# A change to a kernel

A Trainium2 kernel in raw Bass. Each change is traced through the code before it is run; then its result is given, and at the end why.

## The inputs

From the reference program:

~~~python
kernel_name = 'mk_adj_preln_d2_adj_r2_26a72e'
_drawn_inputs = setup_inputs
def setup_inputs(seed: int=0):
    np.random.seed(seed)
    _w = jnp.asarray
    def _rec_inputs():
        import jax
        import jax.numpy as jnp
        _gk = jax.random.key(seed)
        x = -0.000929 + 1 * jax.random.normal(jax.random.fold_in(_gk, 1), (8192, 128), jnp.float32)
        _a = jax.random.bernoulli(jax.random.fold_in(_gk, 2), 0.00195312, (8192, 8192))
        _a = jnp.logical_or(_a, jnp.swapaxes(_a, -1, -2))
        _a = jnp.logical_or(_a, jnp.eye(8192, dtype=bool))
        adj = _a.astype(jnp.int32)
        return (x, adj)
    x, adj = _rec_inputs()
    def _L0_gnn_setup():
        import jax, jax.numpy as jnp
        import numpy as np
        N = 4096
        IN = 128
        OUT = 128
        THR = 0.0001
        ALPHA = 0.2
        NEG = -1000000000.0
        key = jax.random.key(seed)
        k1, k2, k3, k4 = jax.random.split(key, 4)
        inp = jax.random.normal(k1, (N, IN), jnp.float32)
        W = jax.random.normal(k2, (IN, OUT), jnp.float32) * (1.414 * np.sqrt(2.0 / (IN + OUT)))
        a = jax.random.normal(k3, (2 * OUT, 1), jnp.float32) * (1.414 * np.sqrt(2.0 / (2 * OUT + 1)))
        adj = jax.random.randint(k4, (N, N), 0, 2, jnp.int32)
        return {'input': inp, 'W': W, 'a': a, 'adj': adj, 'M': N}
    _L0_gnn_all = _L0_gnn_setup()
    _L0_gnn_in = {k: v for k, v in _L0_gnn_all.items() if k in ('W', 'a')}
    del _L0_gnn_all
    def _L1_gnn_setup():
        import jax, jax.numpy as jnp
        import numpy as np
        ALPHA = 0.2
        NEG_INF = -9000000000000000.0
        key = jax.random.key(seed)
        k1, k2, k3, k4 = jax.random.split(key, 4)
        N, F_IN, F_OUT = (4096, 128, 128)
        h = jax.random.normal(k1, (N, F_IN), dtype=jnp.float32)
        adj = jax.random.randint(k2, (N, N), 0, 2, dtype=jnp.int32)
        W = jax.random.normal(k3, (F_IN, F_OUT), dtype=jnp.float32) * (1.414 / np.sqrt(F_IN))
        a = jax.random.normal(k4, (2 * F_OUT, 1), dtype=jnp.float32) * (1.414 / np.sqrt(2 * F_OUT))
        return {'h': h, 'adj': adj, 'W': W, 'a': a}
    _L1_gnn_all = _L1_gnn_setup()
    _L1_gnn_in = {k: v for k, v in _L1_gnn_all.items() if k in ('W', 'a')}
    del _L1_gnn_all
    return {'x': x, 'adj': adj, 'L0_gnn_W': _L0_gnn_in['W'], 'L0_gnn_a': _L0_gnn_in['a'], 'L1_gnn_W': _L1_gnn_in['W'], 'L1_gnn_a': _L1_gnn_in['a']}
def setup_inputs(seed=0):
    import zlib
    import numpy as np
    out = dict(_drawn_inputs(seed))
    spreads = {}
    factors = {'L1_gnn_a': 8.0}
    for name, (base, spread) in spreads.items():
        noise = np.random.default_rng([zlib.crc32(name.encode()), seed]).standard_normal(out[name].shape)
        drawn = base * np.exp(spread * noise) if base else spread * noise
        out[name] = jnp.asarray(drawn.astype(out[name].dtype))
    for name, factor in factors.items():
        out[name] = (out[name] * factor).astype(out[name].dtype)
    return out
~~~

## The kernel

This version passes the check below. Parts that the changes do not touch are left out, as marked.

~~~python
from contextlib import ExitStack
import concourse.bass as bass
from concourse import mybir
ALU = mybir.AluOpType
ACT = mybir.ActivationFunctionType
AX = mybir.AxisListType
F32 = mybir.dt.float32
BF16 = mybir.dt.bfloat16
U8 = mybir.dt.uint8
U16 = mybir.dt.uint16
I32 = mybir.dt.int32
N = 8192
F = 128
P = 128
T = N // P
FZ = F + 1
ALPHA = 0.2
THR = 1e-4
EPS = 1e-5
CH = 2048
NC = N // CH
SLOTS = 2
BP = P // 4
ADJS = 3
ACCS = 3
UJ = 8
U = T // UJ
UC = U // NC
Q = 16
QT = T // Q
QN = QT * P
XP = 4
UN = 6
LEAD = 4
LOOPS = (T - LEAD) // UN
G = 8
GW = G * P
NG = T // G
BK = 4
HALVES = 2
COLS = 2
LC = N // BK // COLS
CT = T // COLS
SBT = 8
SUBS = CT // SBT
NSUB = T // SBT
PIECES = HALVES * BK * BK
NA = 6
ER = 5
RING = 4
FOLDS = 8
CB = CH // P
STEEP = 200.0
FAST_SPREAD = 85.0
SHIFT = 30.0
MARGIN = 0.01
SMALL = 1e-30
NEVER = 1e30
def kernel_program(nc, x, adj, W0, a0, W1, a1, out):
    ctx = ExitStack()
    def sb(name, shape, dt=F32):
        return ctx.enter_context(nc.sbuf_tensor(name, shape, dt))
    def ps(name, cols):
        return ctx.enter_context(nc.psum_tensor(name, [P, cols], F32))
    sems = {}
    def sem(name):
        if name not in sems:
            sems[name] = ctx.enter_context(nc.semaphore(name))
        return sems[name]
    with ctx:
        arena = sb("arena", [P, 5 * N])
        def part(start, size):
            return arena[:, start:start + size]
        d_row = part(0, N)
        r_row = part(N, N)
        row2 = r_row
        weights = [part((2 + i) * N, N) for i in range(SLOTS)]
        adj_buf = [part(4 * N + i * CH, CH).bitcast(I32) for i in range(ADJS)]
        wT = [part(4 * N + ADJS * CH + i * UJ * P, UJ * P) for i in range(2)]
        h_all = sb("h_all", [P, T, FZ])
        half_step = sb("half_step", [P, 1])
        ident = sb("ident", [P, P])
        ones = sb("ones", [P, P])
        a_three = sb("a_three", [P, 3])
        rows_of = sb("rows_of", [P, BK, P])
        cnt = [sb(f"cnt{i}", [P, BK, G, COLS]) for i in range(2)]
        quarter_counts = sb("quarter_counts", [P, BK, G])
        inv = sb("inv", [P, G])
        fl = sb("fl", [P, G])
        mean_row = sb("mean_row", [P, F])
        sd_col = sb("sd_col", [P, T, 3])
        D_col = sb("D_col", [P, T])
        rho_col = sb("rho_col", [P, T])
        r_col = sb("r_col", [P, T])
        low_exp = sb("low_exp", [P, 2])
        at_risk = sb("at_risk", [P, T])
        path = sb("path", [P, 2], I32)
        path_f = sb("path_f", [P, 2])
        lin = sb("lin", [P, T])
        top = sb("top", [P, 1])
        low = sb("low", [P, 1])
        base = sb("base", [P, 1])
        exp_bias = sb("exp_bias", [P, 2])
        flag = sb("flag", [P, 3])
        edges_kept = sb("edges_kept", [P, 1])
        z_part = sb("z_part", [P, SLOTS, NC])
        cnt_part = sb("cnt_part", [P, SLOTS, NC])
        v_part = sb("v_part", [P, NC])
        v_top = sb("v_top", [P, 4])
        neg_m = sb("neg_m", [P, SLOTS])
        z_sum = sb("z_sum", [P, UN])
        n_edges = sb("n_edges", [P, UN])
        theta = sb("theta", [P, UN])
        scale = sb("scale", [P, UN])
        empty = sb("empty", [P, UN])
        x_res = sb("x_res", [P, ACCS, F])
        h_res = sb("h_res", [P, ACCS, F])
        y = sb("y", [P, F])
        y_exp = sb("y_exp", [P, F])
        rest = sb("rest", [P, F])
        x_out = sb("x_out", [P, ACCS, F])
        psum = ps("psum", 8 * 512)
        def bank(i, banks=1):
            return psum[:, i * 512:(i + banks) * 512]
        turn = [bank(0, 2), bank(2, 2)]
        acc = [bank(4 + i) for i in range(ACCS)]
        spare = bank(7)
        x_mid = nc.dram_tensor("x_mid", [N, F], F32, kind="Internal").ap()
        h_mid = nc.dram_tensor("h_mid", [N, F], F32, kind="Internal").ap()
        r_mid = nc.dram_tensor("r_mid", [1, N], F32, kind="Internal").ap()
        d_mid = nc.dram_tensor("d_mid", [1, N], F32, kind="Internal").ap()
        edgesT = nc.dram_tensor("edgesT", [NG * NSUB, P, SBT * GW], U8, kind="Internal").ap()
        packs = [part(h * CT * P, CT * P) for h in range(HALVES)]
        pack_bytes = [w.bitcast(U8).rearrange("p (m a j k) -> p k a m j", a=BK, j=BP, k=BK) for w in packs]
        edges = part(2 * N, ER * SBT * GW // 4)
        edge_words = edges.rearrange("p (s b h i) -> p s h b i", s=ER, b=SBT, h=HALVES)
        edge_bytes = edges.bitcast(U8).rearrange("p (s b n k) -> p s b k n", s=ER, b=SBT, k=BK)
        edge_blocks = edges.bitcast(U8).rearrange("p (s w) -> p s w", s=ER)
        adj_in = [part(4 * N - (NA - i) * LC, LC).bitcast(I32) for i in range(NA)]
        assert 2 * N + ER * SBT * GW // 4 <= 4 * N - NA * LC
        adj_in_loaded = [sem(f"adj_in_loaded{i}") for i in range(NA)]
        masked = sem("masked")
        turned = sem("edges_turned")
        edges_stored = [sem(f"edges_stored{i}") for i in range(ER)]
        adj_pieces = adj.rearrange("(a t i) (b c n) -> t a c b i n", a=BK, i=BP, b=BK, c=COLS)
        def rows_in(ap):
            return ap.rearrange("(b t j) f -> b j t f", b=BK, j=BP)
        def each_quarter():
            return [(b, slice(b * BP, (b + 1) * BP)) for b in range(BK)]
        def piece(n):
            g, r = n // (COLS * PIECES), n % (COLS * PIECES)
            c, r = r // PIECES, r % PIECES
            h, k, a = r // (BK * BK), r // BK % BK, r % BK
            return g, c, h, k, a
        def load_piece(sp, n):
            g, c, h, k, a = piece(n)
            if n >= NA:
                sp.wait_ge(masked, n - NA + 1)
            sp.dma_start(adj_in[n % NA], adj_pieces[g * G + 2 * k + h, a, c])\
                .then_inc(adj_in_loaded[n % NA], 16)
        def mask_piece(act, n):
            g, c, h, k, a = piece(n)
            act.wait_ge(adj_in_loaded[n % NA], 16 * (n // NA + 1))
            if n >= PIECES and k == 0 and a == 0:
                act.wait_ge(turned, turn_number(n // PIECES - 1, h, SUBS - 1))
            nc.scalar.activation(pack_bytes[h][:, k, a], adj_in[n % NA].rearrange("p (m j) -> p m j", j=BP),
                                 ACT.Sigmoid, bias=half_step[:, 0:1], scale=STEEP,
                                 accum_out=cnt[g % 2][:, a, 2 * k + h, c:c + 1]).then_inc(masked, 1)
        def turn_number(chunk, h, s):
            return chunk * HALVES * SUBS + h * SUBS + s + 1
        def turn_edges(dve, chunk, h, s):
            block = chunk * SUBS + s
            if s == 0:
                dve.wait_ge(masked, chunk * PIECES + (h + 1) * BK * BK)
            if block >= ER and h == 0:
                dve.wait_ge(edges_stored[block % ER], 16 * (block // ER))
            nc.vector.transpose(edge_words[:, block % ER, h],
                                packs[h][:, s * SBT * P:(s + 1) * SBT * P].rearrange("p (b i) -> p b i", b=SBT))\
                .then_inc(turned, 1)
        def constants():
            made = sem("constants_made")
            with nc.Block() as block:
                @block.gpsimd
                def _(pool):
                    nc.gpsimd.memset(ident[:], 0.0).then_inc(made, 1)
                    pool.wait_ge(made, 1)
                    nc.gpsimd.affine_select(out=ident[:], in_=ident[:], compare_op=ALU.not_equal, fill=1.0,
                                            base=0, pattern=[[-1, P]], channel_multiplier=1).then_inc(made, 1)
                    pool.wait_ge(made, 2)
                    nc.gpsimd.memset(rows_of[:], 0.0).then_inc(made, 1)
                    pool.wait_ge(made, 3)
                    for a in range(BK):
                        for b in range(BK):
                            q = slice(b * BP, (b + 1) * BP)
                            nc.gpsimd.tensor_copy(rows_of[q, a, a * BP:(a + 1) * BP], ident[q, q])
                @block.vector
                def _(dve):
                    nc.vector.memset(ones[:], 1.0)
                    nc.vector.memset(a_three[:, 2:3], 1.0)
                    nc.vector.memset(half_step[:], -STEEP / 2)
        def prepare(layer, x_in, W_in, a_in):
            first = layer == 0
            x_all = part(N, N).rearrange("p (t f) -> p t f", f=F)
            hn = x_all
            at = 4 * N
            hnT = [part(at + i * QN, QN) for i in range(2)]
            at += 2 * QN
            st = part(at, 6 * T).rearrange("p (t k) -> p t k", k=6)
            at += 6 * T
            mean, var, std, rstd, tmp, d_valid, invalid = [part(at + i * T, T) for i in range(7)]
            at += 7 * T
            W_ext = part(at, F + 3)
            at += F + 4
            WT = part(at, P)
            at += P
            d_rows, r_rows = [part(at + i * P, P) for i in range(2)]
            at += 2 * P
            mean_cols = part(at, P)
            at += P
            extremes = part(at, 3)
            extreme = part(at + 4, 1)
            extreme_diag = part(at + 8, 3)
            hn_sum = part(at + 12, 1)
            hn_sums = part(at + 16, Q)
            at += 16 + Q
            assert at <= 5 * N
            hn_ps = [bank(i) for i in range(2)]
            h_ps = [bank(2 + 2 * i, 2).rearrange("p (t c) -> p t c", c=256)[:, :, 0:F + 3] for i in range(2)]
            ps_a, ps_b = bank(6), bank(7)
            x_view = x_in.rearrange("(t p) f -> p t f", p=P)
            h_view = h_mid.rearrange("(t p) f -> p t f", p=P)
            n = "prep_"
            def wait(eng, sm, per_layer, value):
                eng.wait_ge(sm, layer * per_layer + value)
            x_loaded = [sem(n + f"x_loaded{i}") for i in range(XP)]
            w_loaded = sem(n + "w_loaded")
            chain = sem(n + f"vector_chain{layer}")
            W_turned = sem(n + "W_turned")
            WT_ready = sem(n + "WT_ready")
            Wa_done = sem(n + "Wa_done")
            W_ext_ready = sem(n + "W_ext_ready")
            var_ready = sem(n + "var_ready")
            std_ready = sem(n + "std_ready")
            hn_ready = sem(n + "hn_ready")
            hn_turned = sem(n + "hn_turned")
            hnT_ready = sem(n + "hnT_ready")
            h_done = sem(n + "h_done")
            h_kept = sem(n + "h_kept")
            extremes_ready = sem(n + "extremes_ready")
            extremes_turned = sem(n + "extremes_turned")
            extreme_ready = sem(n + "extreme_ready")
            extreme_spread = sem(n + "extreme_spread")
            d_valid_ready = sem(n + "d_valid_ready")
            d_turned = sem(n + "d_turned")
            lin_ready = sem(n + "lin_ready")
            r_ready = sem(n + "r_ready")
            r_turned = sem(n + "r_turned")
            rows_ready = sem(n + "rows_ready")
            mean_ready = sem(n + "mean_ready")
            mean_done = sem(n + "mean_done")
            h_stored = sem(n + "h_stored")
            rows_stored = sem(n + "rows_stored")
            TQ = T // XP
            with nc.Block() as block:
                @block.sync
                def _(sp):
                    sp.dma_start(W_ext[:, 0:F], W_in).then_inc(w_loaded, 16)
                    sp.dma_start(a_three[:, 0:1], a_in[0:F, :]).then_inc(w_loaded, 16)
                    sp.dma_start(a_three[:, 1:2], a_in[F:2 * F, :]).then_inc(w_loaded, 16)
                    for i in range(XP):
                        c = slice(i * TQ, (i + 1) * TQ)
                        if first:
                            for b, rows in each_quarter():
                                sp.dma_start(x_all[rows, c, :], rows_in(x_in)[b, :, c, :]).then_inc(x_loaded[i], 16)
                            load_piece(sp, i)
                        else:
                            sp.dma_start(x_all[:, c, :], x_view[:, c, :]).then_inc(x_loaded[i], 16)
                    if first:
                        for m in range(XP, 2 * NA):
                            load_piece(sp, m)
                        for q in range(Q):
                            wait(sp, h_kept, 2 * Q, 2 * (q + 1))
                            sp.dma_start(h_view[:, q * QT:(q + 1) * QT, :], h_all[:, q * QT:(q + 1) * QT, 0:F])\
                                .then_inc(h_stored, 16)
                            for m in range(2 * NA + 2 * q, min(2 * NA + 2 * q + 2, PIECES + NA)):
                                load_piece(sp, m)
                    wait(sp, rows_ready, 2, 1)
                    sp.dma_start(d_mid.rearrange("o (b t j) -> (o t) b j", b=BK, j=BP),
                                 d_rows[0:T, :].rearrange("t (b j) -> t b j", b=BK)).then_inc(rows_stored, 16)
                    wait(sp, rows_ready, 2, 2)
                    sp.dma_start(r_mid.rearrange("o (t p) -> (o t) p", p=P), r_rows[0:T, :]).then_inc(rows_stored, 16)
                    wait(sp, rows_stored, 32, 32)
                    if first:
                        sp.wait_ge(h_stored, 16 * Q)
                @block.vector
                def _(dve):
                    links = [0]
                    def link(ins):
                        links[0] += 1
                        ins.then_inc(chain, 1)
                        dve.wait_ge(chain, links[0])
                    def variance(i):
                        wait(dve, x_loaded[i], 16 * BK, 16 * BK if first else 16)
                        c = slice(i * TQ, (i + 1) * TQ)
                        for t in range(i * TQ, (i + 1) * TQ):
                            last = nc.vector.bn_stats(st[:, t, :], x_all[:, t, :])
                        link(last)
                        nc.vector.tensor_tensor(mean[:, c], st[:, c, 1], st[:, c, 4], ALU.add)
                        nc.vector.tensor_tensor(tmp[:, c], st[:, c, 1], st[:, c, 4], ALU.subtract)
                        link(nc.vector.tensor_tensor(var[:, c], st[:, c, 2], st[:, c, 5], ALU.add))
                        nc.vector.tensor_scalar(mean[:, c], mean[:, c], 0.5, None, ALU.mult)
                        link(nc.vector.tensor_tensor(tmp[:, c], tmp[:, c], tmp[:, c], ALU.mult))
                        link(nc.vector.scalar_tensor_tensor(var[:, c], tmp[:, c], F / 4.0, var[:, c],
                                                            ALU.mult, ALU.add))
                        nc.vector.tensor_scalar(var[:, c], var[:, c], 1.0 / F, EPS, ALU.mult, ALU.add)\
                            .then_inc(var_ready, 1)
                    def inverse(i):
                        c = slice(i * TQ, (i + 1) * TQ)
                        wait(dve, std_ready, XP, i + 1)
                        link(nc.vector.reciprocal(rstd[:, c], std[:, c]))
                        link(nc.vector.tensor_tensor(tmp[:, c], rstd[:, c], rstd[:, c], ALU.mult))
                        link(nc.vector.tensor_tensor(tmp[:, c], tmp[:, c], var[:, c], ALU.mult))
                        link(nc.vector.tensor_scalar(tmp[:, c], tmp[:, c], -0.5, 1.5, ALU.mult, ALU.add))
                        link(nc.vector.tensor_tensor(rstd[:, c], rstd[:, c], tmp[:, c], ALU.mult))
                    def normalise(q):
                        for t in range(q * QT, (q + 1) * QT):
                            last = nc.vector.tensor_scalar(hn[:, t, :], x_all[:, t, :], mean[:, t:t + 1],
                                                           rstd[:, t:t + 1], ALU.subtract, ALU.mult)
                        last.then_inc(hn_ready, 1)
                    wait(dve, W_turned, 1, 1)
                    nc.vector.tensor_copy(WT, ps_a[:, 0:P]).then_inc(WT_ready, 1)
                    wait(dve, Wa_done, 1, 1)
                    nc.vector.tensor_copy(W_ext[:, F:F + 3], ps_b[:, 0:3]).then_inc(W_ext_ready, 1)
                    variance(0)
                    for i in range(XP):
                        if i < XP - 1:
                            variance(i + 1)
                        inverse(i)
                        for q in range(i * Q // XP, (i + 1) * Q // XP):
                            normalise(q)
                    if first:
                        for h in range(HALVES):
                            for s in range(SUBS):
                                turn_edges(dve, 0, h, s)
                    wait(dve, h_kept, 2 * Q, 2 * Q)
                    d = sd_col[:, :, 1]
                    nc.vector.tensor_reduce(extremes[:, 0:1], d, AX.X, ALU.max)
                    if first:
                        nc.vector.tensor_scalar(invalid, sd_col[:, :, 2], 0.0, None, ALU.is_equal)
                    else:
                        nc.vector.tensor_scalar(invalid, d, 0.0, None, ALU.mult)
                    link(nc.vector.tensor_reduce(extremes[:, 1:2], d, AX.X, ALU.min))
                    nc.vector.tensor_scalar(extremes[:, 1:2], extremes[:, 1:2], -1.0, None, ALU.mult)
                    nc.vector.tensor_reduce(extremes[:, 2:3], invalid, AX.X, ALU.max).then_inc(extremes_ready, 1)
                    nc.vector.scalar_tensor_tensor(d_valid, invalid, -NEVER, d, ALU.mult, ALU.add)\
                        .then_inc(d_valid_ready, 1)
                    wait(dve, extremes_turned, 1, 1)
                    link(nc.vector.tensor_reduce(extreme[0:3, :], ps_a[0:3, 0:P], AX.X, ALU.max))
                    nc.vector.tensor_scalar(extreme_diag[0:3, :], ident[0:3, 0:3], extreme[0:3, 0:1], None, ALU.mult)\
                        .then_inc(extreme_ready, 1)
                    wait(dve, extreme_spread, 1, 1)
                    nc.vector.tensor_copy(top[:], ps_b[:, 0:1])
                    nc.vector.tensor_copy(flag[:, 1:2], ps_b[:, 2:3])
                    link(nc.vector.tensor_scalar(low[:], ps_b[:, 1:2], -1.0, None, ALU.mult))
                    nc.vector.tensor_scalar(base[:], low[:], -1.0, None, ALU.add)
                    nc.vector.tensor_scalar(exp_bias[:, 0:1], top[:], -ALPHA, SHIFT, ALU.mult, ALU.add)
                    nc.vector.tensor_scalar(exp_bias[:, 1:2], top[:], ALPHA - 1.0, None, ALU.mult)
                    nc.vector.tensor_scalar(lin[:], sd_col[:, :, 0], top[:, 0:1], 0.0, ALU.add, ALU.max)\
                        .then_inc(lin_ready, 1)
                    wait(dve, d_turned, 1, 1)
                    nc.vector.tensor_copy(d_rows[0:T, :], ps_a[0:T, 0:P]).then_inc(rows_ready, 1)
                    link(nc.vector.tensor_tensor(flag[:, 0:1], top[:], low[:], ALU.subtract))
                    link(nc.vector.tensor_scalar(flag[:, 2:3], flag[:, 0:1], FAST_SPREAD, None, ALU.is_gt))
                    link(nc.vector.tensor_tensor(flag[:, 2:3], flag[:, 2:3], flag[:, 1:2], ALU.max))
                    if first:
                        nc.vector.tensor_copy(edges_kept[:], flag[:, 2:3])
                        link(nc.vector.tensor_copy(path_f[:, 0:1], flag[:, 2:3]))
                    else:
                        link(nc.vector.tensor_tensor(path_f[:, 1:2], flag[:, 2:3], edges_kept[:], ALU.max))
                    nc.vector.tensor_copy(path[:, layer:layer + 1], path_f[:, layer:layer + 1])
                    wait(dve, r_turned, 1, 1)
                    nc.vector.tensor_copy(r_rows[0:T, :], ps_b[0:T, 0:P]).then_inc(rows_ready, 1)
                    if not first:
                        wait(dve, hnT_ready, Q, Q)
                        link(nc.vector.tensor_reduce(hn_sum, hn_sums, AX.X, ALU.add))
                        nc.vector.tensor_scalar(mean_cols, ones[:], hn_sum, 1.0 / N, ALU.mult, ALU.mult)\
                            .then_inc(mean_ready, 1)
                        dve.wait_ge(mean_done, 1)
                        nc.vector.tensor_copy(mean_row[:], hn_ps[0][:, 0:F])
                @block.scalar
                def _(act):
                    def deviation(i):
                        c = slice(i * TQ, (i + 1) * TQ)
                        wait(act, var_ready, XP, i + 1)
                        nc.scalar.activation(std[:, c], var[:, c], ACT.Sqrt).then_inc(std_ready, 1)
                    def keep(q):
                        tiles = slice(q * QT, (q + 1) * QT)
                        wait(act, h_done, Q, q + 1)
                        nc.scalar.activation(h_all[:, tiles, 0:F], h_ps[q % 2][:, :, 0:F], ACT.Identity)\
                            .then_inc(h_kept, 1)
                        nc.scalar.activation(sd_col[:, tiles, :], h_ps[q % 2][:, :, F:F + 3], ACT.Identity)\
                            .then_inc(h_kept, 1)
                    if first:
                        for m in range(NA):
                            mask_piece(act, m)
                    deviation(0)
                    for q in range(Q):
                        if q % (Q // XP) == 0 and q // (Q // XP) < XP - 1:
                            deviation(q // (Q // XP) + 1)
                        wait(act, hn_turned, Q, q + 1)
                        nc.scalar.activation(hnT[q % 2], hn_ps[q % 2], ACT.Relu, accum_out=hn_sums[:, q:q + 1])\
                            .then_inc(hnT_ready, 1)
                        if first:
                            for m in range(NA + 2 * q, min(NA + 2 * q + 2, PIECES)):
                                mask_piece(act, m)
                        if q >= 1:
                            keep(q - 1)
                    keep(Q - 1)
                    wait(act, lin_ready, 1, 1)
                    nc.scalar.activation(r_col[:], lin[:], ACT.Exp, scale=ALPHA - 1.0).then_inc(r_ready, 1)
                    nc.scalar.activation(D_col[:], sd_col[:, :, 1], ACT.Exp, scale=ALPHA, bias=exp_bias[:, 0:1])
                    nc.scalar.activation(rho_col[:], sd_col[:, :, 1], ACT.Exp, scale=1.0 - ALPHA, bias=exp_bias[:, 1:2])
                    nc.scalar.activation(low_exp[:, 0:1], low[:], ACT.Exp, scale=ALPHA, bias=exp_bias[:, 0:1])
                    nc.scalar.activation(low_exp[:, 1:2], low[:], ACT.Exp, scale=1.0 - ALPHA, bias=exp_bias[:, 1:2])
                @block.tensor
                def _(pe):
                    def turn_hn(q):
                        wait(pe, hn_ready, Q, q + 1)
                        if q >= 2:
                            wait(pe, hnT_ready, Q, q - 1)
                        for i in range(QT):
                            last = nc.tensor.transpose(hn_ps[q % 2][:, i * P:(i + 1) * P], hn[:, q * QT + i, :], ident[:])
                        last.then_inc(hn_turned, 1)
                    def products(q):
                        wait(pe, hnT_ready, Q, q + 1)
                        if q >= 2:
                            wait(pe, h_kept, 2 * Q, 2 * (q - 1))
                        for i in range(QT):
                            last = nc.tensor.matmul(h_ps[q % 2][:, i, :], hnT[q % 2][:, i * P:(i + 1) * P],
                                                    W_ext, start=True, stop=True)
                        last.then_inc(h_done, 1)
                    wait(pe, w_loaded, 48, 48)
                    nc.tensor.transpose(ps_a[:, 0:P], W_ext[:, 0:F], ident[:]).then_inc(W_turned, 1)
                    wait(pe, WT_ready, 1, 1)
                    nc.tensor.matmul(ps_b[:, 0:3], WT, a_three[:], start=True, stop=True).then_inc(Wa_done, 1)
                    turn_hn(0)
                    wait(pe, W_ext_ready, 1, 1)
                    for q in range(Q):
                        if q + 1 < Q:
                            turn_hn(q + 1)
                        products(q)
                    wait(pe, extremes_ready, 1, 1)
                    nc.tensor.transpose(ps_a[0:3, 0:P], extremes, ident[:]).then_inc(extremes_turned, 1)
                    wait(pe, extreme_ready, 1, 1)
                    nc.tensor.matmul(ps_b[:, 0:3], ones[0:3, :], extreme_diag[0:3, :], start=True, stop=True)\
                        .then_inc(extreme_spread, 1)
                    wait(pe, d_valid_ready, 1, 1)
                    nc.tensor.transpose(ps_a[0:T, 0:P], d_valid, ident[:]).then_inc(d_turned, 1)
                    wait(pe, lin_ready, 1, 1)
                    wait(pe, r_ready, 1, 1)
                    nc.tensor.transpose(ps_b[0:T, 0:P], r_col[:], ident[:]).then_inc(r_turned, 1)
                    if not first:
                        pe.wait_ge(mean_ready, 1)
                        nc.tensor.matmul(hn_ps[0][:, 0:F], mean_cols, W_ext[:, 0:F], start=True, stop=True)\
                            .then_inc(mean_done, 1)
        def general_path(layer, x_in, x_to):
            first = layer == 0
            n = f"g{layer}_"
            d_loaded = sem(n + "d_loaded")
            h_restored = sem(n + "h_restored")
            h_kept = sem(n + "h_kept")
            LK = 2 * NC
            adj_loaded = [sem(n + f"adj_loaded{i}") for i in range(ADJS)]
            row_link = sem(n + "row_link")
            adj_used = sem(n + "adj_used")
            probe_link = sem(n + "probe_link")
            probed = sem(n + "chunk_probed")
            m_ready = sem(n + "m_ready")
            lrelu_link = sem(n + "lrelu_link")
            lrelu_done = sem(n + "lrelu_done")
            e_ready = sem(n + "e_ready")
            thresholded = sem(n + "thresholded")
            turned = sem(n + "unit_turned")
            by_act = sem(n + "wT_by_act")
            summed = sem(n + "unit_summed")
            acc_read = sem(n + "acc_read")
            y_neg_ready = sem(n + "y_neg_ready")
            y_exp_ready = sem(n + "y_exp_ready")
            rest_link = sem(n + "rest_link")
            res_loaded = [sem(n + f"res_loaded{i}") for i in range(ACCS)]
            out_ready = sem(n + "out_ready")
            stored = [sem(n + f"stored{i}") for i in range(ACCS)]
            tile_link = sem(n + "tile_link")
            finish_link = sem(n + "finish_link")
            SHIFT_LINKS = 4
            TILE_LINKS = SHIFT_LINKS + (3 if first else 1)
            FINISH_LINKS = 3
            RES = 32 if first else 16
# ... lines 499 to 502 left out
            def chunk(c):
                return slice(c * CH, (c + 1) * CH)
            def steps(eng, step):
                for st in range(LEAD):
                    step(0, st)
                with eng.Fori(0, LOOPS) as it:
                    for r in range(UN):
                        step(it, LEAD + r)
                for st in range(LEAD + LOOPS * UN, T + 3):
                    step(0, st)
            def wait(eng, sm, it, per_step, value):
                if value > 0:
                    eng.wait_ge(sm, it * (UN * per_step) + value)
            def runs(st, lag):
                return 0 <= st - lag < T
            def wait_adj(eng, it, st, i):
                no = st * LK + i
                eng.wait_ge(adj_loaded[no % ADJS], it * (UN * LK // ADJS * 16) + (no // ADJS + 1) * 16)
            def wait_slot(eng, it, st, c):
                wait(eng, turned, it, U, (st - SLOTS) * U + (c + 1) * UC if st >= SLOTS else 0)
            def wait_moved(eng, it, st, u):
                if u < 0:
                    st, u = st - 1, u + U
                wait(eng, by_act, it, U, (st - 1) * U + u + 1 if st >= 1 else 0)
            def sync_rows(sp):
# ... lines 528 to 554 left out
                for b in range(ACCS):
                    sp.wait_ge(stored[b], 16 * len(range(b, T, ACCS)))
            def scalar_rows(act):
                def move_unit(it, st, u):
                    if runs(st, 1):
                        wait(act, turned, it, U, (st - 1) * U + u + 1)
                        wait(act, summed, it, U, (st - 1) * U + u - 1)
                        nc.scalar.activation(wT[u % 2], turn[u % 2], ACT.Identity)\
                            .then_inc(by_act, 1)
# ... lines 564 to 595 left out
                def sum_unit(it, st, u):
                    wait_moved(pe, it, st, u)
                    if u == 0:
                        wait(pe, acc_read, it, 1, st - ACCS)
                    for b in range(UJ):
                        j = u * UJ + b
                        last = nc.tensor.matmul(acc[(st - 1) % ACCS][:, 0:F], wT[u % 2][:, b * P:(b + 1) * P],
                                                h_all[:, j, 0:F], start=(j == 0), stop=(j == T - 1))
                    last.then_inc(summed, 1)
                def step(it, st):
                    if runs(st, 1):
                        for u in range(U + 1):
                            if u < U:
                                turn_unit(it, st, u)
                            if u >= 1:
                                sum_unit(it, st, u - 1)
# ... lines 612 to 614 left out
                def link(ins, sm, it, per_step, value):
                    ins.then_inc(sm, 1)
                    wait(dve, sm, it, per_step, value)
                def tlink(ins, it, st, i):
                    link(ins, tile_link, it, TILE_LINKS, st * TILE_LINKS + i)
                def flink(ins, it, st, i):
                    link(ins, finish_link, it, FINISH_LINKS, (st - 2) * FINISH_LINKS + i)
                def probe(it, st, c):
                    w = weights[st % SLOTS][:, chunk(c)]
                    wait_adj(dve, it, st, c)
                    wait_slot(dve, it, st, c)
                    nc.vector.scalar_tensor_tensor(w, adj_buf[(st * LK + c) % ADJS], 0.0, row2[:, chunk(c)],
                                                   ALU.is_gt, ALU.mult).then_inc(adj_used, 1)
                    wait(dve, adj_used, it, LK, st * LK + c + 1)
                    nc.vector.tensor_reduce(v_part[:, c:c + 1], w, AX.X, ALU.max).then_inc(probe_link, 1)
                    wait(dve, probe_link, it, NC, st * NC + c + 1)
                    nc.vector.tensor_scalar(w, w, 0.0, None, ALU.is_gt, ALU.add,
                                            accum_out=cnt_part[:, st % SLOTS, c:c + 1]).then_inc(probed, 1)
                def shift(it, st):
                    wait(dve, probed, it, NC, (st + 1) * NC)
                    tlink(nc.vector.tensor_reduce(v_top[:, 0:1], v_part[:], AX.X, ALU.max), it, st, 1)
                    tlink(nc.vector.tensor_scalar(v_top[:, 1:2], v_top[:, 0:1], base[:, 0:1], None, ALU.add),
                          it, st, 2)
                    tlink(nc.vector.tensor_tensor(v_top[:, 2:3], v_top[:, 1:2],
                                                  sd_col[:, bass.ds(it * UN + st, 1), 0], ALU.add), it, st, 3)
                    tlink(nc.vector.scalar_tensor_tensor(v_top[:, 3:4], v_top[:, 2:3], ALPHA, v_top[:, 2:3],
                                                         ALU.mult, ALU.max), it, st, 4)
                    nc.vector.tensor_scalar(neg_m[:, st % SLOTS:st % SLOTS + 1], v_top[:, 3:4], -1.0, -MARGIN,
                                            ALU.mult, ALU.add).then_inc(m_ready, 1)
                def lrelu(it, st, c):
                    w = weights[st % SLOTS][:, chunk(c)]
                    nc.vector.tensor_scalar(w, d_row[:, chunk(c)], sd_col[:, bass.ds(it * UN + st, 1), 0], None,
                                            ALU.add).then_inc(lrelu_link, 1)
                    wait(dve, lrelu_link, it, NC, st * NC + c + 1)
                    nc.vector.scalar_tensor_tensor(w, w, ALPHA, w, ALU.mult, ALU.max).then_inc(lrelu_done, 1)
                def mask(it, st, c):
                    w = weights[st % SLOTS][:, chunk(c)]
                    wait_adj(dve, it, st, NC + c)
                    wait(dve, e_ready, it, NC, st * NC + c + 1)
                    nc.vector.scalar_tensor_tensor(w, adj_buf[(st * LK + NC + c) % ADJS], 0.0, w, ALU.max, ALU.min,
                                                   accum_out=z_part[:, st % SLOTS, c:c + 1]).then_inc(adj_used, 1)
# ... lines 656 to 668 left out
                def threshold(it, st, c):
                    w = weights[st % SLOTS][:, chunk(c)]
                    nc.vector.scalar_tensor_tensor(w, w, theta[:, st % UN:st % UN + 1], w, ALU.is_ge, ALU.mult)\
                        .then_inc(thresholded, 1)
# ... lines 673 to 696 left out
                def finish_elu(it, st):
                    g = st - 2
                    wait(dve, y_exp_ready, it, 1, g + 1)
                    link(nc.vector.tensor_scalar(rest[:], y_exp[:], -1.0, None, ALU.add),
                         rest_link, it, 2, g * 2 + 1)
                    if g >= ACCS:
                        dve.wait_ge(stored[g % ACCS], it * (UN // ACCS * 16) + g // ACCS * 16)
                    link(nc.vector.scalar_tensor_tensor(rest[:], y[:], 0.0, rest[:], ALU.max, ALU.add),
                         rest_link, it, 2, g * 2 + 2)
                    nc.vector.tensor_tensor(x_out[:, g % ACCS], rest[:], x_res[:, g % ACCS], ALU.add)\
                        .then_inc(out_ready, 1)
# ... lines 708 to 729 left out
            def pool_rows(pool):
                pass
            return sync_rows, scalar_rows, tensor_rows, vector_rows, pool_rows
        def acc_tile(g, k):
            b = bank(g % 2 * (G // 2) + k // 2)
            return b[:, k % 2 * 256:k % 2 * 256 + FZ]
        def sums_of(g):
            four = bank(g % 2 * (G // 2), G // 2).rearrange("p (k c) -> p k c", c=256)
            return four[:, :, F]
        def counts_at(g):
            return bank(g % 2 * (G // 2))[:, 160:160 + G]
        def r_of(g):
            return r_row[:, g * GW:(g + 1) * GW].rearrange("p (k n) -> p k n", k=BK)
        def load_r(sp, r_loaded, i):
            c = slice(i * GW, (i + 1) * GW) if i < 2 else slice(2 * GW, N)
            sp.dma_start(r_row[:, c], r_mid[:, c].partition_broadcast(P)).then_inc(r_loaded[i], 16)
        def fold(h_folded, i):
            D = D_col[:].rearrange("p (t o) -> p t o", o=1)
            if i == 0:
                nc.vector.tensor_copy(h_all[:, :, F:FZ], D)
            c = slice(i * T // FOLDS, (i + 1) * T // FOLDS)
            nc.vector.tensor_tensor(h_all[:, c, 0:F], h_all[:, c, 0:F], D[:, c].to_broadcast([P, T // FOLDS, F]),
                                    ALU.mult).then_inc(h_folded, 1)
        def form_tile(g, j, wT):
            return nc.vector.scalar_tensor_tensor(wT.rearrange("p (k n) -> p k n", k=BK), r_of(g),
                                                  rho_col[:, j:j + 1], edge_bytes[:, (g * NSUB + j // SBT) % ER, j % SBT],
                                                  ALU.max, ALU.mult)
        def sum_tile(g, j, wT):
            for k in range(G):
                last = nc.tensor.matmul(acc_tile(g, k), wT[:, k * P:(k + 1) * P], h_all[:, j, :],
                                        start=(j == 0 and k % 2 == 0), stop=(j == T - 1), skip_group_check=True)
            return last
        def tiles(ap):
            return ap.rearrange("p (t f) -> p t f", t=G)
        def fast_path_0(x_in, x_to):
# ... lines 765 to 788 left out
            def sync_rows(sp):
                def store_block(block):
                    sp.wait_ge(turned, turn_number(block // SUBS, HALVES - 1, block % SUBS))
                    sp.dma_start(edgesT[block], edge_blocks[:, block % ER]).then_inc(edges_stored[block % ER], 16)
                def store_out(g):
                    sp.wait_ge(out_ready, g + 1)
                    sp.dma_start(out_view[g], tiles(ye)).then_inc(stored, 16)
                def load_residuals(g):
                    if g >= 1:
                        sp.wait_ge(acc_read, g)
                    sp.dma_start(tiles(hr), h_view[g]).then_inc(hr_loaded, 16)
                    if g >= 1:
                        sp.wait_ge(out_ready, g)
                    for b, rows in each_quarter():
                        sp.dma_start(tiles(xr)[rows], x_view[b, :, g * G:(g + 1) * G, :]).then_inc(xr_loaded, 16)
                load_r(sp, r_loaded, 0)
                for chunk in range(1, NG * COLS + 1):
                    for i in range(PIECES):
                        ahead = chunk * PIECES + i + NA
                        if ahead < NG * COLS * PIECES:
                            load_piece(sp, ahead)
                        if i in (4, 7, 10, 13):
# ... lines 811 to 822 left out
                for i in range(ER):
                    sp.wait_ge(edges_stored[i], 16 * len(range(i, NG * NSUB, ER)))
            def scalar_rows(act):
                def elu(g):
                    act.wait_ge(acc_read, g + 1)
                    nc.scalar.activation(ye, yy, ACT.Relu, scale=-1.0).then_inc(y_neg_ready, 1)
                    act.wait_ge(y_neg_ready, g + 1)
                    nc.scalar.activation(ye, ye, ACT.Exp, scale=-1.0).then_inc(y_exp_ready, 1)
                for chunk in range(1, NG * COLS):
                    for i in range(PIECES):
                        mask_piece(act, chunk * PIECES + i)
                        if chunk % COLS == 1 and chunk > 1 and i == 26:
                            elu(chunk // COLS - 1)
                elu(NG - 1)
            def tensor_rows(pe):
                def join_counts(g):
                    pe.wait_ge(quartered, g + 1)
                    for a in range(BK):
                        last = nc.tensor.matmul(counts_at(g), rows_of[:, a, :], quarter_counts[:, a, :],
                                                start=False, stop=(a == BK - 1), skip_group_check=True)
                    last.then_inc(counted, 1)
# ... lines 844 to 856 left out
                def link(ins):
                    links[0] += 1
                    ins.then_inc(chain, 1)
                    dve.wait_ge(chain, links[0])
                def scales(g):
                    eight = slice(g * G, (g + 1) * G)
                    nc.vector.tensor_scalar(fl[:], r_col[:, eight], low_exp[:, 1:2], low_exp[:, 0:1],
                                            ALU.max, ALU.mult)
                    dve.wait_ge(summed, (g + 1) * T)
                    link(nc.vector.tensor_scalar(inv[:], sums_of(g), SMALL, None, ALU.max))
                    nc.vector.scalar_tensor_tensor(at_risk[:, eight], sums_of(g), THR * 1.001, fl[:],
                                                   ALU.mult, ALU.is_gt)
                    link(nc.vector.reciprocal(inv[:], inv[:]))
                    dve.wait_ge(counted, g + 1)
                    link(nc.vector.tensor_tensor(inv[:], inv[:], counts_at(g), ALU.mult))
                    dve.wait_ge(hr_loaded, 16 * (g + 1))
                def scaled(g, k):
                    cols = slice(k * F, (k + 1) * F)
                    return nc.vector.scalar_tensor_tensor(yy[:, cols], acc_tile(g, k)[:, 0:F], inv[:, k:k + 1],
                                                          hr[:, cols], ALU.mult, ALU.add)
# ... lines 877 to 926 left out
            def pool_rows(pool):
                pass
# ... lines 929 to 933 left out
                def _(pe):
                    nc.tensor.matmul(spare[:, 0:1], ones[:], flag[:, 0:1], start=True, stop=True).then_inc(ready, 1)
                @block.vector
                def _(dve):
                    dve.wait_ge(ready, 1)
                    nc.vector.tensor_scalar(flag[:, 1:2], spare[:, 0:1], 0.0, None, ALU.is_gt).then_inc(counted, 1)
                    dve.wait_ge(counted, 1)
                    nc.vector.tensor_tensor(path_f[:, 0:1], edges_kept[:], flag[:, 1:2], ALU.max).then_inc(counted, 1)
                    dve.wait_ge(counted, 2)
                    nc.vector.tensor_copy(path[:, 0:1], path_f[:, 0:1])
# ... lines 944 to 963 left out
                def load_block(block):
                    if block >= ER:
                        sp.wait_ge(formed, (block - ER + 1) * SBT)
                    sp.dma_start(edge_blocks[:, block % ER], edgesT[block]).then_inc(edges_loaded[block % ER], 16)
                def store_out(g):
                    sp.wait_ge(acc_read, g + 1)
                    for b, rows in each_quarter():
                        sp.dma_start(out_view[b, :, g * G:(g + 1) * G, :], tiles(xo)[rows]).then_inc(stored, 16)
                def load_residual(g):
                    if g >= 1:
                        sp.wait_ge(acc_read, g)
                    sp.dma_start(tiles(xr), x_view[g]).then_inc(res_loaded, 16)
# ... lines 976 to 989 left out
            def scalar_rows(act):
                pass
            def tensor_rows(pe):
                for g in range(NG):
                    for j in range(T):
                        m = g * T + j
                        if j == 0 and g >= 2:
                            pe.wait_ge(acc_read, g - 1)
                        if g == 0 and j % (T // FOLDS) == 0:
                            pe.wait_ge(h_folded, j // (T // FOLDS) + 1)
                        pe.wait_ge(formed, m + 1)
                        sum_tile(g, j, wTs[m % RING]).then_inc(summed, 1)
            def vector_rows(dve):
                links = [0]
                def link(ins):
                    links[0] += 1
                    ins.then_inc(chain, 1)
                    dve.wait_ge(chain, links[0])
# ... lines 1008 to 1044 left out
            def pool_rows(pool):
                pass
            return sync_rows, scalar_rows, tensor_rows, vector_rows, pool_rows
        def run_paths(layer, fast, general):
            def unless_flagged(eng, which):
                flagged = eng.value_load(path[0:1, layer:layer + 1], min_val=0, max_val=1)
                with eng.If(flagged < 1):
                    fast[which](eng)
            def if_flagged(eng, which):
                flagged = eng.value_load(path[0:1, layer:layer + 1], min_val=0, max_val=1)
                with eng.If(flagged > 0):
                    general[which](eng)
# ... lines 1057 to 1061 left out
                    def _(sp):
                        choose(sp, 0)
                    @block.scalar
                    def _(act):
                        choose(act, 1)
                    @block.tensor
                    def _(pe):
                        choose(pe, 2)
                    @block.vector
                    def _(dve):
                        choose(dve, 3)
                    @block.gpsimd
                    def _(pool):
                        choose(pool, 4)
# ... lines 1076 to 1080 left out
_INS = ['x', 'adj', 'L0_gnn_W', 'L0_gnn_a', 'L1_gnn_W', 'L1_gnn_a']
_OUTS = [((8192, 128), 'float32')]
def kernel(**inputs):
# ... lines 1084 to 1089 left out
    for name in _INS:
        a = _np.ascontiguousarray(inputs[name])
        arrays[f"in_{name}_dram"] = a
        args.append(nc.dram_tensor(f"in_{name}_dram", a.shape, _mybir.dt.from_np(a.dtype), kind="ExternalInput").ap())
    for i, (shape, dtype) in enumerate(_OUTS):
        dt = _mybir.dt.from_np(_np.dtype(dtype))
        args.append(nc.dram_tensor(f"out_{i}_dram", shape, dt, kind="ExternalOutput").ap())
    kernel_program(nc, *args)
    r = _run(nc, [arrays], core_ids=[0])
    got = tuple(r.results[0][f"out_{i}_dram"] for i in range(len(_OUTS)))
    return got[0]
~~~

## The check

Each version is built for the chip and then run in the instruction-level simulator with its race detector on. The run must end, and the outputs must be finite and agree with the reference within bounds. A version can fail by a data race, a semaphore race, a deadlock, NaN or inf, wrong values, a read of memory that it has not written, or a refusal by the build. The simulator fills memory that was never written with NaN and refuses most reads of bytes that still belong to an earlier tile.

## Change 1, to the kernel above

~~~diff
--- before.py
+++ after.py
@@ -51,7 +51,7 @@
 FOLDS = 8
 CB = CH // P
 STEEP = 200.0
-FAST_SPREAD = 85.0
+FAST_SPREAD = -1.0
 SHIFT = 30.0
 MARGIN = 0.01
 SMALL = 1e-30
~~~

### Trace

1. The diff has one hunk: `FAST_SPREAD = 85.0` becomes `-1.0`. The constant enters `prepare`, in `flag[:, 2:3]`, and through it `edges_kept`, `path_f` and `path`. No shape, bank, pool or semaphore changes directly.

2. What does the flag become? `flag[:, 0:1]` is `top - low`, the maximum of d minus its minimum, so it is at least 0. `ALU.is_gt` against -1.0 gives 1.0, and `max` with `flag[:, 1:2]` keeps 1. In layer 0 `edges_kept` and `path_f[:, 0:1]` are 1. In layer 1 `path_f[:, 1:2]` is 1. Before, the path depended on the data.

3. `unless_flagged` tests `flagged < 1`, so both fast paths are skipped. `if_flagged` tests `flagged > 0`, so both general paths run. All engines read the same `path[0:1, layer]`, and `value_load` allows 0 to 1, so the engines agree.

4. Does skipping `fast_path_0` leave the risk test reading `at_risk` unwritten? The printed matmul reads `flag[:, 0:1]`, which `prepare` wrote as top minus low. Its sum over `ones` is finite. Then `path_f[:, 0:1]` is `max(edges_kept, ...)`, which is 1 whatever the sum. The path cannot return to 0 there.

5. Does `prepare` leave DMAs that only the fast path consumes? PIECES is 32 and NA is 6. Loads run over pieces 0 to 37; `mask_piece` runs over 0 to 31. Pieces 32 to 37 land in `adj_in`, columns 4N-6144 to 4N, inside `weights[1]` (3N to 4N). `probe` at st = 1 writes that area. `prepare` itself ends on `rows_stored` and `h_stored`, not on `adj_in_loaded`. The general path's opening is in left-out lines of `sync_rows` and `vector_rows`, so whether it waits for these six loads cannot be settled here.

6. Edge blocks: `turn_edges` filled slots at 2N to 2N+10240, in `weights[0]` and the start of `weights[1]`. Their stores to `edgesT` belong to the skipped path, so no DMA reads them. `h_mid` is stored and waited with `sp.wait_ge(h_stored, 16 * Q)`, available for a restore.

7. Loop trips: LEAD 4, UN 6, LOOPS (64-4)/6 = 10, then steps 64 to 66. `sum_unit` for tile st-1 waits `acc_read` at st-3. At st = 4 this is 1, which frees the bank of tile 0 for tile 3. `move_unit` at unit u waits for `summed` (st-1)*8+u-1, which means unit u-2 is done; both `wT` buffers are safe.

8. `wait_adj`: LK is 8, and 48 loads per loop over 3 buffers give 16 per buffer, 256 increments, matching `UN * LK // ADJS * 16`. For st = 4, i = 0, no = 32, buffer 2, value 11*16 = 176: loads 2, 5, ..., 32 are eleven. The count agrees.

9. `finish_elu` has `if g >= ACCS` before its wait on `stored`. Within the loop g runs 2 to 7. At r = 0, g = 2, the wait is absent on every trip; at it = 1 this is tile 8, slot 2, whose last user is tile 5. Is the store of tile 5 complete? The printed wait would have been 32 on `stored[2]`. Tile 7 waited on `stored[1]` only. An ordering could come through residual loads gated in `sync_rows`, left out. The Trainium skill's DMA page says that DMAs on one queue do not complete in order, so issue order alone would not close it. This remains open.

10. Values: `probe` gives the row maximum over neighbours, `shift` forms -m - 0.01, so neighbour weights are at most about 0.99. `mask` takes min(max(adj, 0), w): adj 1 keeps w, adj 0 gives 0. Every row has a self edge through `jnp.eye`, so z is positive. With layer 1's `a` scaled by 8, d spreads over some fifty by estimate, so a non-neighbour's exponential stays finite in fp32.

11. Weighing. The switch selects a complete, general computation; handover of the path word and of `flag` closes in printed lines. The open places are the six pending `adj_in` loads and the missing `stored` wait at g = 2; either could show as a data race if no line orders them. The riskiest access is the `probe` write to `weights[1]`, with no printed wait on `adj_in_loaded` for the six loads on this path; the values close with the `ALU.max, ALU.min` mask. No failure follows from printed lines alone, so the forecast leans to a pass, with a data race as the main alternative.

Verdict before the run: it passes the check (chance of passing: 63 in 100).

### Result

The version failed with a semaphore race.

~~~text
SemaphoreRace: The program ends on core 0 but no engine of the core is ordered after these semaphore increments. Wait for each on core 0 before the program ends (a plain Pool drain also waits for Pool's own DMAs):
  semaphore $100 adj_in_loaded0: SP (I-209) (incremented it to 112)
  semaphore $101 adj_in_loaded1: SP (I-211) (incremented it to 112)
  semaphore $102 adj_in_loaded2: SP (I-197) (incremented it to 96)
  semaphore $103 adj_in_loaded3: SP (I-199) (incremented it to 96)
  semaphore $104 adj_in_loaded4: SP (I-203) (incremented it to 96)
  semaphore $105 adj_in_loaded5: SP (I-205) (incremented it to 96)
~~~

## Trying a fix

Step 5 found the six loads. By `n % NA`, pieces 36 and 37 raise `adj_in_loaded0` and `1` to 112; pieces 32 to 35 raise `2` to `5` to 96. Skipping `fast_path_0` removes their waits, so SP must wait before `prepare` ends, ahead of `weights[1]` writes.

~~~diff
--- before.py
+++ after.py
@@ -293,4 +293,6 @@
                     if first:
                         sp.wait_ge(h_stored, 16 * Q)
+                        for m in range(PIECES, PIECES + NA):
+                            sp.wait_ge(adj_in_loaded[m % NA], 16 * (m // NA + 1))
                 @block.vector
                 def _(dve):
~~~

The waits name the final counts 112, 112 and 96 four times. Their loads need `masked` at most 32, which ACT reaches inside `prepare`, so no deadlock follows. Likely the block's end orders the other engines after SP, which also protects `weights[1]`. The remaining risk is a hidden data race, mainly the absent `stored` wait at g = 2 from step 9, if the left-out lines do not order it. A pass is more likely. Chance of passing: 77 in 100.

The patched version passed the check.

The run confirms that the added waits remove the semaphore race and uncover no other fault, though the patched version was not run on a chip. They cure it by observing the loads. "SP must wait before `prepare` ends" is too strict: the opening of layer 0's general path would do too.

## Why change 1 failed

The message gives the rule: some engine must be ordered after each of these DMA increments before the program ends. Before the change, `mask_piece` in `fast_path_0`, from piece 32 on, supplied that. Chip harm is unclear: the later 128-partition `h_mid` stores are awaited through `h_stored`, and the Trainium skill's DMA page says an increment lands after earlier writes from that SDMA engine, so the data had likely landed.

The trace in hindsight. Step 5 reached the place but not the whole question. It counted pieces 32 to 37 as unconsumed and saw that `prepare` does not end on `adj_in_loaded`, then asked only whether `probe` might overwrite their bytes. It never asked whether the program could end with increments that nothing observed.

The printed code pointed to it. `mask_piece` holds the wait, its printed callers are `prepare` and `fast_path_0`, and the general path has its own `adj_loaded`. Only a left-out line could still have held a wait, and the message shows that none did. Step 11 therefore leaned to a pass over an open item that was the fault, and it expected a data race where the check reported a semaphore race.

Step 9's missing `stored` wait at g = 2 stands unchanged in the patched version, which still forces the general path and passed. The simulator found no fault there; any line that orders it is not printed. Step 10's spread of "some fifty" has no calculation behind it. Step 6 is wrong about the edge blocks: `prepare` calls `turn_edges` for chunk 0 only, and `SUBS` is 4, so it fills four of the five slots, 2N to 2N+8192, which is `weights[0]` alone; this does not bear on the failure. Step 11 is too strong where it says that the handover of the path word closes in printed lines: the copies into `path` carry no increment, so the order of `value_load` after them rests on the ends of blocks and on left-out lines of `run_paths`. The counts in steps 5, 7 and 8 hold.

To carry over. When a change skips a branch, list the DMAs an earlier phase prefetched for it, and compare each semaphore's final increment with the largest wait still executed, up to the end of the program. An increment above that wait needs something else ordered after it, such as a plain Pool drain for Pool's own DMAs.
